# A change to a kernel

A Trainium2 kernel in raw Bass. Each change is traced through the code before it is run; then its result is given, and at the end why.

## The inputs

The reference program's inputs, by name, type and shape:

~~~text
x: float32 [1250, 1024]
src: int32 [20000]
dst: int32 [20000]
edge_weight: float32 [20000]
L0_gnn_qmask: float32 [50, 60, 2]
L0_gnn_W1: float32 [1024, 512]
L0_gnn_b1: float32 [512]
L0_gnn_gate_w: float32 [4, 1024, 1]
L0_gnn_gate_b: float32 [4, 1]
L1_gnn_bias: float32 [1024]
L2_gnn_W: float32 [1024, 1024]
L2_gnn_b: float32 [1024]
L3_gnn_W: float32 [1024, 1024]
L3_gnn_a: float32 [1, 2048]
~~~

## The kernel

This version passes the check below. Parts that the changes do not touch are left out, as marked.

~~~python
from contextlib import ExitStack
import concourse.bass as bass
from concourse import mybir
ALU = mybir.AluOpType
ACT = mybir.ActivationFunctionType
AX_X = mybir.AxisListType.X
F32 = mybir.dt.float32
F32R = mybir.dt.float32r
BF16 = mybir.dt.bfloat16
F16 = mybir.dt.float16
I32 = mybir.dt.int32
I16 = mybir.dt.int16
P = 128
D = 1024
HID = 512
GATES = 4
N = 1250
E = 20000
T = -(-N // P)
NP = T * P
KT = D // P
WT_TILES = KT
SPAN = 5
WINDOWS = N // SPAN
# ... lines 25 to 30 left out
EP = 125
EDGE_TILES = 2
EDGE_ROWS = E // EP // EDGE_TILES
SPARE = WINDOWS * EP - E
RING = 3
HALF_GROUP = PER_GROUP // 2
# ... lines 37 to 44 stand in the diff
HT = T // 2
BANK = 512
# ... lines 47 to 58 left out
KIB = 1024
def build_program(nc, x, src, dst, edge_weight, w1, b1, gate_w, gate_b, bias1, w2, b2, w3, att, out):
# ... lines 61 to 63 left out
    R_Y = base
    R_W = R_Y + 80 * KIB
    R_C = R_W + 64 * KIB
    R_X = R_C + T * NP * 2
    R_S = R_X + 32 * KIB
    places = [R_S]
    def at(name, shape, dtype, offset):
        return nc.alloc_sbuf_tensor_at(name, shape, dtype, offset=offset)
# ... lines 72 to 79 left out
    def sem(name):
        return ctx.enter_context(nc.semaphore(name))
    def sems(name, n):
        return [sem(f"{name}{i}") for i in range(n)]
    ps = ctx.enter_context(nc.psum_tensor("ps", [P, 8 * BANK], F32))
    x1_dram = nc.dram_tensor("x_after_0", (NP, D), F32).ap()
    x2_dram = nc.dram_tensor("x_after_1", (NP, D), F32).ap()
    x3_dram = nc.dram_tensor("x_after_2", (NP, D), F32).ap()
    count_dram = nc.dram_tensor("count_rows", (NP, NP), I16).ap()
    wt_dram = nc.dram_tensor("weight_rows", (NP, D), F32).ap()
    xin = [at(f"xin{b}", [P, D], F32, R_X + b * 4 * KIB) for b in range(2)]
    xres = [at(f"xres{b}", [P, D], F32, R_X + (8 + 4 * b) * KIB) for b in range(2)]
    hT_hi = [at(f"hT_hi{b}", [P, KT, P], F32R, R_X + (16 + 8 * b) * KIB) for b in range(2)]
    hT_lo = [at(f"hT_lo{b}", [P, KT, P], F32R, R_X + (20 + 8 * b) * KIB) for b in range(2)]
# ... lines 94 to 100 stand in the diff
    w_raw = at("w_raw", [P, KT, D], F32, R_Y + 32 * KIB)
    w_hi = at("w_hi", [P, KT, D], F32R, R_Y)
    w_lo = at("w_lo", [P, KT, D], F32R, R_Y + 32 * KIB)
    g = at("g", [P, T, HID], F32, R_Y)
    g_hi = at("g_hi", [P, T, HID], F32R, R_Y + 20 * KIB)
    g_lo = at("g_lo", [P, T, HID], F32R, R_Y + 40 * KIB)
# ... lines 107 to 134 left out
    def packed(place):
        o = [place]
        def build(name, shape, dtype):
            size = 4 if dtype in (F32, F32R, I32) else 2
            for n in shape[1:]:
                size *= n
            offset = o[0]
            o[0] += -(-size // 32) * 32
            assert o[0] <= R_C, name
            return at(name, shape, dtype, offset)
        return build
    build = packed(R_W)
    weights_sd = build("weights_sd", [P, KT, WEIGHT_GROUPS * GROUP_NODES], F32)
    left = [build(f"left{k}", [P, PER_GROUP, P], BF16) for k in range(RING)]
    right = [build(f"right{k}", [P, PER_GROUP, CELLS + 3 * WCELLS], BF16) for k in range(RING)]
    count_b = [build(f"count_b{b}", [P, T, P], BF16) for b in range(2)]
    row_ids = build("row_ids", [P, WINDOWS, 2], BF16)
    cell_ids = build("cell_ids", [P, WINDOWS, 2], BF16)
# ... lines 153 to 160 stand in the diff
    ew_rows = prep("ew_rows", [P, EDGE_TILES, EP], F32)
    dst_h = prep("dst_h", [P, EDGE_TILES, EP], F16)
# ... lines 163 to 165 left out
    firsts = prep("firsts", [P, WINDOWS], F32)
# ... lines 167 to 171 left out
    edges = prep("edges", [P, 5, WINDOWS], F32)
    here = prep("here", [P, WINDOWS], I32)
    src_i = prep("src_i", [P, WINDOWS], I32)
    low_i = prep("low_i", [P, WINDOWS], I32)
# ... lines 176 to 195 left out
    ones = small("ones", [P, P], F32)
# ... lines 197 to 207 left out
    gb = small("gb", [P, GATES], F32)
# ... lines 209 to 215 left out
    gb_col = small("gb_col", [P, 1], F32)
    consts_landed = sem("consts_landed")
    firsts_done = sem("firsts_done")
    consts_done = sem("consts_done")
    xin_landed = sems("xin_landed", 2)
# ... lines 221 to 225 left out
    h_transposed = sems("h_transposed", 2)
    hT_hi_ready = sem("hT_hi_ready")
    hT_lo_ready = sem("hT_lo_ready")
    product_ready = sems("product_ready", 2)
    product_read = sems("product_read", 2)
# ... lines 231 to 240 stand in the diff
    class Dense:
        def __init__(self, n):
            self.n = n
        def pairs(self, i):
# ... lines 245 to 252 stand in the diff
            return HT * (self.n - 1) + i
    dense = [Dense(n) for n in range(4)]
# ... lines 255 to 265 left out
    blend_chain = sem("blend_chain")
    picked_copied = sem("picked_copied")
    ids_chain = sem("ids_chain")
    ids_ready = sem("ids_ready")
# ... lines 270 to 279 left out
    count_stored = sems("count_stored", 2)
    weights_stored = sems("weights_stored", 2)
# ... lines 282 to 300 left out
    gw_landed = sem("gw_landed")
# ... lines 302 to 308 left out
    mask_hi_ready = sem("mask_hi_ready")
    mask_lo_ready = sem("mask_lo_ready")
# ... lines 311 to 319 stand in the diff
    cnt_used = sems("cnt_used", SLOTS)
# ... lines 321 to 326 left out
    agg_landed = sems("agg_landed", 2)
    agg_stored = sems("agg_stored", 2)
# ... lines 329 to 352 left out
    gat_landed = sems("gat_landed", 2)
    gat_added = sem("gat_added")
    gat_stored = sems("gat_stored", 2)
    al_copied = sem("al_copied")
    gb_chain = sem("gb_chain")
# ... lines 358 to 362 left out
    PRODUCT0 = [ps[:, (5 - b) * BANK:(6 - b) * BANK] for b in range(2)]
# ... lines 364 to 404 left out
        for half in range(2):
# ... lines 406 to 410 left out
    def scale_dve(dve, d, i, b):
# ... lines 412 to 418 left out
        nc.vector.tensor_scalar(c, q, -0.5, 1.5, ALU.mult, ALU.add).then_inc(ln_chain, 1)
# ... lines 420 to 430 left out
    def transposed_act(act, d, i, b):
        t = 2 * i + b
        act.wait_ge(h_transposed[b], d.pairs(i + 1))
        nc.scalar.activation(hT_hi[b][:, :, :].rearrange("p k m -> p (k m)"), TRANSPOSED,
                             ACT.Copy).then_inc(hT_hi_ready, 1)
    def transposed_dve(dve, d, i, b):
        t = 2 * i + b
        dve.wait_ge(hT_hi_ready, d.tiles(t + 1))
        nc.vector.tensor_tensor(hT_lo[b][:, :, :].rearrange("p k m -> p (k m)"), TRANSPOSED,
                                hT_hi[b][:, :, :].rearrange("p k m -> p (k m)").bitcast(F32),
                                ALU.subtract).then_inc(hT_lo_ready, 1)
    def transpose_pe(pe, d, i, b):
# ... lines 443 to 447 left out
        last.then_inc(h_transposed[b], 1)
    def product_pe(pe, d, i, b, first, transpose_next):
# ... lines 450 to 452 left out
        pe.wait_ge(product_read[b], d.pairs(i))
        for k in range(KT):
# ... lines 455 to 461 stand in the diff
                        last = nc.tensor.matmul(PRODUCT[d.n][b][:, half * BANK:(half + 1) * BANK], left[:, k, :],
                                                right[:, k, half * BANK:(half + 1) * BANK],
                                                start=(k == 0 and left is hT_hi[b] and right is hi),
                                                stop=(k == KT - 1 and left is hT_lo[b]))
        last.then_inc(product_ready[b], 1)
# ... lines 467 to 500 left out
    def dense_act(act, d, finish, nxt=None, late=None):
# ... lines 502 to 507 left out
        if nxt is not None:
# ... lines 509 to 515 stand in the diff
        finish(HT - 1, 0)
        if nxt is not None:
            split_act(act, nxt, range(KT // 2, KT))
# ... lines 519 to 529 left out
    def settled(eng, semaphore, value):
        eng.wait_ge(semaphore, value)
        eng.sem_inc(settles, 1)
    @block.sync
    def _(sp):
# ... lines 535 to 540 left out
        load_edges(ew_rows, edge_weight, ew_landed)
# ... lines 542 to 556 stand in the diff
            sp.sem_inc(gen_stored, 1)
            with sp.Fori(0, T) as a:
                with sp.Fori(0, GENERAL_CHUNKS) as c:
                    settled(sp, gen_used, a * GENERAL_CHUNKS + c + 1)
# ... lines 561 to 563 left out
                settled(sp, gen_row_ready, a + 1)
                sp.dma_start(count_dram[rows(a), :], count_row[0][:, :]).then_inc(gen_stored, 16)
                sp.dma_start(wt_dram[rows(a), :], weight_row[0][:, :]).then_inc(gen_stored, 16)
                settled(sp, gen_stored, 32 * (a + 1) + 1)
        for b in range(2):
            sp.wait_ge(weights_stored[b], 16 * WT_TILES // 2)
            sp.wait_ge(count_stored[b], 16 * HT)
        for b in range(2):
            sp.wait_ge(product_ready[b], HT)
        sp.wait_ge(built, 3)
        load_weights(sp, dense[1], wt_dram)
        with sp.Fori(0, GATES - 1) as r:
            settled(sp, gates_ready, T * (r + 1))
            sp.dma_start(gw[:, :], gate_w[bass.ds(r + 1, 1)].rearrange("k c a -> (k c a)").partition_broadcast(P)
                         ).then_inc(gw_landed, 16)
# ... lines 579 to 587 stand in the diff
        load_x1(0)
        sp.dma_start(row_all[:, :], bias1.partition_broadcast(P)).then_inc(bias1_landed, 16)
        sp.wait_ge(mask_used[SLOTS - 1], 2 * 2 * GATES)
# ... lines 591 to 601 left out
        sp.dma_start(row_all[:, :], b2.partition_broadcast(P)).then_inc(b2_landed, 16)
        for b in range(2):
            sp.wait_ge(product_ready[b], d.pairs(HT))
# ... lines 605 to 623 left out
        def load3(i, b):
            sp.dma_start(xres[b][:, :], x3_dram[rows(2 * i + b), :]).then_inc(gat_landed[b], 16)
        def store3(i, b):
            settled(sp, gat_added, 2 * i + b + 1)
            sp.dma_start(out[rows(2 * i + b), :], xres[b][:, :]).then_inc(gat_stored[b], 16)
# ... lines 629 to 637 left out
        for half in range(2):
            sp.wait_ge(gat_added, T + half)
            cols = slice(half * HID, (half + 1) * HID)
            sp.dma_start(out[(T - 1) * P:N, cols], xres[1][0:N - (T - 1) * P, cols]).then_inc(gat_stored[1], 16)
        sp.wait_ge(gat_stored[1], 16 * (HT + 1))
    @block.gpsimd
    def _(pool):
        nc.gpsimd.memset(ones[:, :], 1.0).then_inc(consts_done, 1)
        nc.gpsimd.memset(zeros[:, :], 0.0).then_inc(consts_done, 1)
        pool.wait_ge(consts_done, 1)
# ... lines 648 to 654 stand in the diff
                       allow_small_or_imprecise_dtypes=True).then_inc(firsts_done, 1)
        nc.gpsimd.iota(firsts[:, :], [[SPAN, WINDOWS]], base=0, channel_multiplier=0,
# ... lines 657 to 659 left out
        nc.gpsimd.memset(countT[:, :, N:NP], 0).then_inc(firsts_done, 1)
        pool.wait_ge(consts_done, 3)
        nc.gpsimd.tensor_copy(ident_b[:, :], ident[:, :]).then_inc(consts_done, 1)
# ... lines 663 to 670 left out
        nc.gpsimd.tensor_tensor(left_over[0], ew_whole, part[0], ALU.subtract).then_inc(parts_chain, 1)
        pool.wait_ge(parts_chain, 2)
        nc.gpsimd.tensor_copy(part[1], left_over[0]).then_inc(parts_chain, 1)
        pool.wait_ge(parts_chain, 3)
# ... lines 675 to 689 stand in the diff
            if a < WT_TILES:
                pool.wait_ge(weights_copied, a + 1)
                pool.dma_start(wt_dram[a * P:(a + 1) * P, :], weight_row[a % 2][:, :]).then_inc(weights_stored[a % 2], 16)
        pool.wait_ge(complete_ready, 1)
        whole = pool.value_load(complete[0:1, 0:1], min_val=0, max_val=1)
        with pool.If(whole == 0):
            for b in range(2):
                pool.wait_ge(count_stored[b], 16 * HT)
            nc.gpsimd.iota(iota_f[:, :], [[1, NP]], base=0, channel_multiplier=0,
# ... lines 699 to 701 left out
            with pool.Fori(0, T) as a:
                settled(pool, gen_copied, 2 * (a + 1) + 1)
# ... lines 704 to 732 stand in the diff
        def store1(i, b):
            t = 2 * i + b
            settled(pool, product_read[b], d.pairs(i + 1))
            nc.gpsimd.tensor_tensor(xres[b][:, :], xres[b][:, :], row_all[:, :], ALU.add).then_inc(res_added, 1)
            settled(pool, res_added, d.residuals(t + 1))
# ... lines 738 to 745 stand in the diff
                store1(i, b)
# ... lines 747 to 749 left out
        def load2(i, b):
            pool.dma_start(xres[b][:, :], x2_dram[rows(2 * i + b), :]).then_inc(agg_landed[b], 16)
        def store2(i, b):
            settled(pool, agg_read, 2 * GRP + 2 * i + b + 1)
            pool.dma_start(x3_dram[rows(2 * i + b), :], xres[b][:, :]).then_inc(agg_stored[b], 16)
# ... lines 755 to 761 left out
        for b in range(2):
            store2(HT - 1, b)
            pool.dma_start(att_all[b][:, :], att[0, b * D:(b + 1) * D].partition_broadcast(P)).then_inc(att_landed, 16)
        def sum_e(grp, s, first):
# ... lines 766 to 771 left out
            elif s < T - 1:
                nc.gpsimd.tensor_tensor(e_part[:, :], e_part[:, :], att_e[s][:, :], ALU.add).then_inc(e_summed, 1)
            else:
                if not first:
                    settled(pool, gat_ready, GRP * grp)
                nc.gpsimd.tensor_tensor(e_sum[:, :], e_part[:, :], att_e[s][:, :], ALU.add).then_inc(e_summed, 1)
# ... lines 778 to 781 left out
                sum_e(grp, s, False)
# ... lines 783 to 790 stand in the diff
            windows = CELL_SUMS[:, :, 0:HALF_GROUP * width].rearrange("p n (w c) -> p n w c", c=width)
            def moved(to, some, first, tiles):
                d0 = g * GROUP_NODES
                return nc.scalar.activation(
                    to[:, :, d0:d0 + GROUP_NODES].rearrange("p s (n w d) -> p n w s d", n=2, d=SPAN),
                    windows[:, :, :, first:first + tiles * SPAN].rearrange("p n w (s d) -> p n w s d", d=SPAN), ACT.Copy)
            moved(countT, windows, 0, T).then_inc(counts_copied, 1)
            if g < WEIGHT_GROUPS:
                moved(weights_sd, windows, CELLS, KT).then_inc(weights_taken, 1)
        def take_weight_rows(a):
            act.wait_ge(weights_transposed, a + 1)
            act.wait_ge(weights_stored[a % 2], 16 * (a // 2))
            nc.scalar.activation(weight_row[a % 2][:, :], ROWS, ACT.Copy).then_inc(weights_copied, 1)
        def take_count_rows(a):
            act.wait_ge(count_transposed, a + 1)
# ... lines 806 to 814 stand in the diff
            for a in tiles_behind(t, place, 1):
                if a < WT_TILES:
# ... lines 817 to 824 left out
        for k in range(KT):
# ... lines 826 to 849 stand in the diff
            place_act(t, 2)
            place_act(t, 3)
        with act.If(whole == 0):
            act.wait_ge(count_row_ready, T)
            for b in range(2):
                act.wait_ge(weights_stored[b], 16 * WT_TILES // 2)
            act.sem_inc(gen_copied, 1)
            act.sem_inc(gen_countT_ready, 1)
            with act.Fori(0, T) as a:
# ... lines 859 to 866 left out
                nc.scalar.activation(countT[:, :, bass.ds(a * P, P)], COUNT_T.rearrange("p (s n) -> p s n", n=P),
                                     ACT.Copy).then_inc(gen_countT_ready, 1)
# ... lines 869 to 885 left out
        def mask_hi_of(q, s):
            k = s % SLOTS
            act.wait_ge(mask_ready, T * q + s + 1)
            nc.scalar.activation(mask_hi[k][:, :], mask[k][:, :], ACT.Copy).then_inc(mask_hi_ready, 1)
        def half_act(q, r, h, split, last=False):
            for s in range(T):
# ... lines 892 to 912 left out
                if h == 1 and s >= HT:
                    t = s - HT
                    act.wait_ge(sum_read, HT * q - HT + t + 1)
                    act.wait_ge(mask_used[t % SLOTS], 2 * q + 1)
                    g_split(t)
                if h == 0 and 1 <= s < 1 + HT:
                    act.wait_ge(sum_read, HT * q - HT + s)
                    g_split(s - 1 + HT)
        act.wait_ge(dis_ready, 1)
        for n in range(2):
            act.wait_ge(product_read[n], 1)
            g_split(n)
        tanh(0, 0, 0, 0)
# ... lines 926 to 932 stand in the diff
            half_act(2 * r + 1, r, 1, True)
            half_act(2 * r + 2, r + 1, 0, True)
        half_act(2 * GATES - 1, GATES - 1, 1, False, last=True)
        transposed_act(act, dense[1], 0, 0)
        dense_act(act, dense[1], lambda i, b: None, dense[2])
        def y_act(d, i, b):
            t = 2 * i + b
            act.wait_ge(product_ready[b], d.pairs(i + 1))
# ... lines 941 to 943 left out
            else:
                nc.scalar.activation(y_all[:, bass.ds(t, 1), 0, :].rearrange("p a n -> p (a n)"), PRODUCT[d.n][b],
                                     ACT.Copy).then_inc(y_hi_ready, 1)
        def counts_act(grp, s, ring=cnt2):
            act.wait_ge(cnt_used[s % SLOTS], 2 * grp + s // SLOTS)
            nc.scalar.activation(ring[s % SLOTS][:, :], countT[:, s, bass.ds(grp * GC, GC)],
                                 ACT.Copy).then_inc(cnt_ready, 1)
        def first_counts():
            act.wait_ge(h_transposed[1], dense[2].pairs(HT))
# ... lines 953 to 977 left out
        def gat_take(m, j, cols=ALL, first=True):
            act.wait_ge(gat_ready, m + 1)
            if first:
                nc.scalar.activation(rden[:, j, 0:1], DEN[j][:, 0:1], ACT.Copy).then_inc(den_taken, 1)
            nc.scalar.activation(gat_sums[j][:, cols], AGG[j][:, cols], ACT.Copy).then_inc(gat_read, 1)
# ... lines 983 to 987 left out
        def attention_act(grp, steps, first, last):
            for s in steps:
# ... lines 990 to 994 left out
                if first and s == HT + 2:
                    act.wait_ge(al_spread, 2)
                    nc.scalar.activation(al_all[:, AL_FIRST * P:NP], TRANSPOSED[:, 0:NP - AL_FIRST * P],
                                         ACT.Copy).then_inc(al_all_ready, 1)
# ... lines 999 to 1003 left out
        def attention_start():
            act.wait_ge(al_spread, 1)
            nc.scalar.activation(al_all[:, 0:AL_FIRST * P], TRANSPOSED, ACT.Copy).then_inc(al_all_ready, 1)
# ... lines 1007 to 1015 left out
        for half in range(2):
            cols = slice(half * HID, (half + 1) * HID)
            gat_take(T - 1 + half, 1, cols, half == 0)
# ... lines 1019 to 1025 stand in the diff
            nc.vector.tensor_copy(row_last[0:EDGE_ROWS, :], dst_rows[0:EDGE_ROWS, :, EP - 1]).then_inc(dst_chain, 1)
            nc.vector.tensor_copy(dst_h[0:EDGE_ROWS, :, :], dst_rows[0:EDGE_ROWS, :, :]).then_inc(dst_chain, 1)
# ... lines 1028 to 1038 left out
        def blend_ends():
            dve.wait_ge(picked_copied, 2)
            nc.vector.tensor_tensor(here[0:EP, :], PICKED[0][0:EP, 0, :], firsts[0:EP, :], ALU.is_ge).then_inc(blend_chain, 1)
            dve.wait_ge(blend_chain, 1)
            for n in range(2):
                nc.vector.copy_predicated(edges[0:EP, n, :], here[0:EP, :], PICKED[n][0:EP, 0, :]).then_inc(blend_chain, 1)
        def name_cells():
            dve.wait_ge(blend_chain, 3)
            nc.vector.tensor_copy(src_i[0:EP, :], edges[0:EP, 1, :]).then_inc(ids_chain, 1)
            nc.vector.tensor_tensor(node[0:EP, :], edges[0:EP, 0, :], firsts[0:EP, :], ALU.subtract).then_inc(ids_chain, 1)
            dve.wait_ge(ids_chain, 2)
            nc.vector.tensor_scalar(low_i[0:EP, :], src_i[0:EP, :], P - 1, None, ALU.bitwise_and).then_inc(ids_chain, 1)
# ... lines 1051 to 1057 stand in the diff
            nc.vector.scalar_tensor_tensor(
                cell_ids[0:EP, :, :], node_out[0:EP, :].unsqueeze(2).to_broadcast([EP, WINDOWS, 2]), 1000.0,
                cell[0:EP, :].unsqueeze(2).to_broadcast([EP, WINDOWS, 2]), ALU.mult, ALU.add).then_inc(ids_ready, 1)
            nc.vector.reduce_sum(captured[0:EP, :], node_out[0:EP, :], AX_X).then_inc(captured_ready, 1)
        def blend_parts():
# ... lines 1063 to 1071 stand in the diff
        def cells(g):
            k = g % RING
            some = slice(g * PER_GROUP, (g + 1) * PER_GROUP)
            if g == 0:
                dve.wait_ge(ids_ready, 3)
# ... lines 1077 to 1107 left out
        def gates(t, count):
            if not isinstance(count, int) or count > 0:
                dve.wait_ge(gates_ready, count)
            if isinstance(count, int) and count < T:
                dve.wait_ge(product_read[t % 2], t // 2 + 1)
            nc.vector.tensor_tensor_reduce(gate_scratch[:, :], g[:, t, :], gw[:, 0:HID], 1.0, 0.0, ALU.mult, ALU.add,
                                           u[:, t:t + 1]).then_inc(u_ready, 1)
            dve.wait_ge(u_ready, count + 1)
            nc.vector.tensor_tensor_reduce(gate_scratch[:, :], g[:, t, :], gw[:, HID:2 * HID], 1.0, gb_col[:, 0:1], ALU.mult, ALU.add,
                                           v[:, t:t + 1]).then_inc(gates_ready, 1)
        def g_rest(t, done):
            dve.wait_ge(g_hi_ready, done + 1)
            nc.vector.scalar_tensor_tensor(g_lo[:, t, :], g[:, t, :], dis[:, 0, t:t + 1], g_hi[:, t, :].bitcast(F32),
                                           ALU.mult, ALU.subtract).then_inc(g_lo_ready, 1)
# ... lines 1122 to 1124 left out
        stats_dve(dve, d0, 0, 1)
        scale_dve(dve, d0, 0, 1)
# ... lines 1127 to 1145 stand in the diff
                blend_ends()
            if t + 1 < T:
# ... lines 1148 to 1153 stand in the diff
            if t == 1:
                judge()
# ... lines 1156 to 1178 stand in the diff
            dve.wait_ge(gen_consts, 2)
            with dve.Fori(0, T) as a:
                with dve.Fori(0, GENERAL_CHUNKS) as c:
# ... lines 1182 to 1187 left out
                    nc.vector.tensor_tensor(gen_rest[0:EP, 0, :], gen_ew[0:EP, :], gen_part[0:EP, 0, :],
                                            ALU.subtract).then_inc(gen_chain, 1)
# ... lines 1190 to 1192 left out
                    nc.vector.tensor_tensor(gen_rest[0:EP, 1, :], gen_rest[0:EP, 0, :], gen_part[0:EP, 1, :],
                                            ALU.subtract).then_inc(gen_chain, 1)
# ... lines 1195 to 1201 left out
                    for k in range(3):
                        last = nc.vector.tensor_tensor(dsel[0:EP, 1 + k], dsel[0:EP, 0],
                                                       gen_part[0:EP, k, :].unsqueeze(2).to_broadcast([EP, CHUNKS, P]),
# ... lines 1205 to 1207 left out
                        last = nc.vector.tensor_scalar(onehot[q][0:EP, :], iota_h[0:EP, :], ends[0:EP, 0, q:q + 1],
                                                       None, ALU.is_equal)
# ... lines 1210 to 1215 stand in the diff
        dve.wait_ge(norm_root_ready, 1)
        nc.vector.reciprocal(dis[:, :, :], norm_root[:, :, :]).then_inc(norm_chain, 1)
# ... lines 1218 to 1222 left out
        nc.vector.tensor_scalar(norm_step[:, :, :], norm_step[:, :, :], -0.5, 1.5, ALU.mult, ALU.add).then_inc(norm_chain, 1)
# ... lines 1224 to 1230 left out
        def mask_rest(q, s):
            k = s % SLOTS
            dve.wait_ge(mask_hi_ready, T * q + s + 1)
            nc.vector.tensor_tensor(mask_lo[k][:, :], mask[k][:, :], mask_hi[k][:, :].bitcast(F32), ALU.subtract).then_inc(mask_lo_ready, 1)
        def take_sums(q, h):
            for dd in range(HT):
# ... lines 1237 to 1241 left out
                nc.vector.scalar_tensor_tensor(g[:, t, :], SUMS[dd], dis[:, 0, t:t + 1], g[:, t, :],
                                               ALU.mult, ALU.add).then_inc(sum_read, 1)
        def half_dve(q, h, nxt, last=False):
            if nxt is not None:
                dve.wait_ge(gw_landed, 16 * (nxt + 1))
                if h == 1:
                    nc.vector.tensor_copy(gb_col[:, :], gb[:, bass.ds(nxt, 1)]).then_inc(gb_chain, 1)
            for s in range(T):
# ... lines 1250 to 1263 left out
                    if s == T - TANH_LEAD + 1:
                        scale_dve(dve, dense[1], 0, 1)
# ... lines 1266 to 1273 stand in the diff
                    continue
                if 1 <= s < 1 + HT:
                    t = s - 1 + (HT if h == 0 else 0)
                    if s == 1:
                        dve.wait_ge(sum_read, HT * q)
                        dve.wait_ge(gb_chain, nxt + 1)
# ... lines 1280 to 1287 left out
        g_rest(0, 0)
        mask_rest(0, 0)
# ... lines 1290 to 1296 stand in the diff
        half_dve(2 * GATES - 1, 1, None, last=True)
        transposed_dve(dve, dense[1], 0, 0)
        take_sums(2 * GATES - 1, 1)
        d1 = dense[1]
        def residual(i, b):
            dve.wait_ge(res_landed[b], 16 * d1.residual_pairs(i + 1))
            dve.wait_ge(product_ready[b], d1.pairs(i + 1))
            nc.vector.tensor_tensor(xres[b][:, :], PRODUCT[1][b], xres[b][:, :], ALU.add).then_inc(product_read[b], 1)
        dense_dve(dve, d1, residual, dense[2])
        d2 = dense[2]
        def y_rest(i, b):
            t = 2 * i + b
            dve.wait_ge(y_hi_ready, t + 1)
            nc.vector.scalar_tensor_tensor(y_all[:, bass.ds(t, 1), 1, :].rearrange("p a n -> p (a n)"), PRODUCT[2][b], dis[:, 1, bass.ds(t, 1)],
                                           y_all[:, bass.ds(t, 1), 0, :].rearrange("p a n -> p (a n)").bitcast(F32),
                                           ALU.mult, ALU.subtract).then_inc(product_read[b], 1)
        def self_loops():
            for t in range(T):
                nc.vector.tensor_tensor(countT[:, t, t * P:(t + 1) * P], countT[:, t, t * P:(t + 1) * P], ident[:, :],
                                        ALU.add).then_inc(loops_added, 1)
        dense_dve(dve, d2, y_rest, late=self_loops)
        def gcn_out(grp, j):
# ... lines 1319 to 1324 left out
            nc.vector.scalar_tensor_tensor(sums, sums, dis[:, 1, t:t + 1], row_all[:, :], ALU.mult, ALU.add).then_inc(agg_chain, 1)
            dve.wait_ge(agg_chain, t + 1)
            dve.wait_ge(agg_landed[j], 16 * (grp + 1))
            nc.vector.scalar_tensor_tensor(xres[j][:, :], sums, 0.0, xres[j][:, :], ALU.max, ALU.add).then_inc(agg_read, 1)
# ... lines 1329 to 1392 left out
        def elu_end(m, grp, j, cols=ALL):
# ... lines 1394 to 1399 left out
            nc.vector.tensor_tensor(xres[j][:, cols], elu_neg[j][:, cols], gat_sums[j][:, cols], ALU.add).then_inc(gat_added, 1)
# ... lines 1401 to 1434 left out
        for half in range(2):
            cols = slice(half * HID, (half + 1) * HID)
            elu_start(T - 1 + half, 1, cols, half == 0)
# ... lines 1438 to 1444 stand in the diff
            for t in range(EDGE_TILES):
# ... lines 1446 to 1463 left out
        def sum_captured():
            pe.wait_ge(captured_ready, 1)
            pe.wait_ge(blend_chain, 6)
            nc.tensor.matmul(MISSED, ones[0:EP, :], captured[0:EP, :], start=True, stop=True).then_inc(captured_summed, 1)
        def cells_pe(g):
            k = g % RING
            pe.wait_ge(cells_ready, g + 1)
            if g == 0:
                pe.wait_ge(blend_chain, 6)
# ... lines 1473 to 1494 left out
        def count_rows_pe(a):
            pe.wait_ge(count_b_ready, a + 1)
            pe.wait_ge(weights_copied, min(a + 1, WT_TILES))
# ... lines 1498 to 1516 left out
        def x1_pe(t):
            b = t % 2
            pe.wait_ge(hT_lo_ready, t + 1)
            pe.wait_ge(product_read[b], t // 2)
            if t == 1:
                pe.wait_ge(blend_chain, 3)
            if t + 1 < T:
                transpose_pe(pe, d0, (t + 1) // 2, (t + 1) % 2)
            for k in range(KT):
                if k % 2 == 0:
                    place_pe(t, k // 2)
                if t == 1 and k == KT // 2:
                    sum_captured()
                if t == T - 1 and k == KT // 2:
# ... lines 1531 to 1547 stand in the diff
        for t in range(T):
# ... lines 1549 to 1724 left out
~~~

## The check

Each version is built for the chip and then run in the instruction-level simulator with its race detector on. The run must end, and the outputs must be finite and agree with the reference within bounds. A version can fail by a data race, a semaphore race, a deadlock, NaN or inf, wrong values, a read of memory that it has not written, or a refusal by the build. The simulator fills memory that was never written with NaN and refuses most reads of bytes that still belong to an earlier tile. The race detector takes semaphore waits and drains, with what follows from them, as order. Queue order serves between TensorE's matmuls and transposes, except in the row-tile case below; on another engine it does not order a compute instruction's write after an earlier compute instruction's read, whatever the distance. It also counts as data races, when nothing orders them, two engines on one PSUM bank and 32-partition quadrant, reads included; two matmuls from different row tiles of one tiling mode into one bank and quadrant; and two Pool instructions in which different Q7 cores both read or both write the same 16 partitions, the cores being counted from each operand's start partition. A wait on an engine's compute instruction covers its earlier compute instructions. Most reads of SBUF or PSUM bytes last written under another tensor's name are refused, padding included.

## Change 1, to the kernel above

~~~diff
--- before.py
+++ after.py
@@ -37,8 +37,7 @@
 FIRST_STEP = 2
 PER_STEP = 4
 LEAD = 2
-BIAS_ROWS = 33
-POOL_LOW = (2, 5, 7)
+GATES_FROM = 4
 CHUNKS = 5
 GENERAL_CHUNKS = E // (EP * CHUNKS)
 HALF = NP // 2
@@ -94,7 +93,6 @@
     w1_raw = at("w1_raw", [P, KT, HID], F32, R_Y + 64 * KIB)
     w1_hi = at("w1_hi", [P, KT, HID], F32R, R_Y + 24 * KIB)
     w1_lo = at("w1_lo", [P, KT, HID], F32R, R_Y + 44 * KIB)
-    b1_raw = at("b1_raw", [P, HID], F32, R_Y + 20 * KIB)
     wt_raw = at("wt_raw", [P, KT, D], F32, R_W + 32 * KIB)
     wt_hi = at("wt_hi", [P, KT, D], F32R, R_W)
     wt_lo = at("wt_lo", [P, KT, D], F32R, R_W + 32 * KIB)
@@ -153,8 +151,7 @@
     ew_ids = build("ew_ids", [P, WINDOWS, 3, 2], BF16)
     iota_b = build("iota_b", [P, P], BF16)
     ident_b = build("ident_b", [P, P], BF16)
-    bias_r = build("bias_r", [P, HID], F32R)
-    ones_r = build("ones_r", [P, P], F32R)
+    b1_all = build("b1_all", [P, HID], F32)
     prep = packed(R_W)
     dst_rows = prep("dst_rows", [P, EDGE_TILES, EP], I32)
     src_rows = prep("src_rows", [P, EDGE_TILES, EP], I32)
@@ -231,10 +228,8 @@
     w_landed = sems("w_landed", 4)
     w_hi_ready = sem("w_hi_ready")
     w_lo_ready = sem("w_lo_ready")
-    w1_lo_pool = sem("w1_lo_pool")
-    bias_landed = sem("bias_landed")
-    bias_hi_ready = sem("bias_hi_ready")
-    bias_ready = sem("bias_ready")
+    copy_landed = sem("copy_landed")
+    first_stored = sem("first_stored")
     res_landed = sems("res_landed", 2)
     res_added = sem("res_added")
     stored = sems("stored", 2)
@@ -245,8 +240,6 @@
             return HT * self.n + i
         def tiles(self, t):
             return T * self.n + t
-        def weights_low(self, k):
-            return KT * self.n - len(POOL_LOW) + k
         def residuals(self, t):
             return T * (self.n - 1) + t
         def residual_pairs(self, i):
@@ -311,9 +304,7 @@
     mask_used = sems("mask_used", SLOTS)
     sum_ready = sem("sum_ready")
     sum_read = sem("sum_read")
-    half_landed = sems("half_landed", 4)
-    half_added = sem("half_added")
-    half_stored = sems("half_stored", 2)
+    half_stored = sems("half_stored", T)
     y_hi_ready = sem("y_hi_ready")
     loops_added = sem("loops_added")
     cnt_ready = sem("cnt_ready")
@@ -455,7 +446,7 @@
             if k == KT // 2 and transpose_next is not None:
                 transpose_next()
             if first:
-                pe.wait_ge(w_lo_ready, d.weights_low(k + 1))
+                pe.wait_ge(w_lo_ready, KT * d.n + k + 1)
             for left, rights in ((hT_hi[b], (hi, lo)), (hT_lo[b], (hi,))):
                 for half in range(2):
                     for right in rights:
@@ -509,7 +500,8 @@
             root_act(act, nxt, 0, 0)
         transposed_act(act, d, HT - 1, 1)
         if nxt is not None:
-            act.wait_ge(half_added, 2 * T)
+            for t in range(T):
+                act.wait_ge(half_stored[t], 16)
             split_act(act, nxt, range(2))
             h_act(act, nxt, 0, 0)
             split_act(act, nxt, range(2, KT // 2))
@@ -542,15 +534,16 @@
         for q in range(4):
             sp.dma_start(w1_raw[:, 2 * q:2 * q + 2, :], w1[2 * q * P:(2 * q + 2) * P, :].rearrange("(k p) n -> p k n", p=P)
                          ).then_inc(w_landed[q], 16)
-        sp.wait_ge(consts_done, 5)
-        for row in (0, BIAS_ROWS - 1):
-            sp.dma_start(b1_raw[row:row + 1, :], b1.rearrange("(a n) -> a n", a=1)).then_inc(bias_landed, 16)
+        sp.dma_start(b1_all[:, :], b1.partition_broadcast(P)).then_inc(consts_landed, 16)
         sp.dma_start(gb[:, :], gate_b.rearrange("k a -> (k a)").partition_broadcast(P)).then_inc(consts_landed, 16)
         sp.dma_start(gw[:, :], gate_w[0].rearrange("c a -> (c a)").partition_broadcast(P)).then_inc(gw_landed, 16)
         for t in range(2, T):
             n = min(P, N - t * P)
             sp.wait_ge(h_transposed[t % 2], t // 2)
             sp.dma_start(xin[t % 2][0:n, :], x[t * P:t * P + n, :]).then_inc(xin_landed[t % 2], 16)
+            sp.dma_start(x1_dram[(t - 2) * P:(t - 1) * P, :], x[(t - 2) * P:(t - 1) * P, :]).then_inc(copy_landed, 16)
+        sp.dma_start(x1_dram[(T - 2) * P:N, :], x[(T - 2) * P:N, :]).then_inc(copy_landed, 16)
+        sp.dma_start(x1_dram[N:NP, :], x[0:NP - N, :]).then_inc(copy_landed, 16)
         sp.wait_ge(complete_ready, 1)
         whole = sp.value_load(complete[0:1, 0:1], min_val=0, max_val=1)
         with sp.If(whole == 0):
@@ -579,9 +572,9 @@
         d = dense[1]
         def load_x1(i):
             for b in range(2):
-                settled(sp, half_stored[b], 16 * (HT + i + 1))
-                if not isinstance(i, int) or i > 0:
-                    settled(sp, h_transposed[b], d.pairs(i))
+                sp.wait_ge(half_stored[2 * i + b], 16)
+                if i > 0:
+                    sp.wait_ge(h_transposed[b], d.pairs(i))
                 sp.dma_start(xin[b][:, :], x1_dram[rows(2 * i + b), :]).then_inc(xin_landed[b], 16)
         for b in range(2):
             sp.wait_ge(h_transposed[b], d.pairs(0))
@@ -648,7 +641,6 @@
         nc.gpsimd.affine_select(out=ident[:, :], in_=ones[:, :], pattern=[[-1, P]], compare_op=ALU.is_equal, fill=0.0,
                                 base=0, channel_multiplier=1).then_inc(consts_done, 1)
         nc.gpsimd.memset(ones_b[:, :], 1.0).then_inc(consts_done, 1)
-        nc.gpsimd.memset(b1_raw[0:BIAS_ROWS, :], 0.0).then_inc(consts_done, 1)
         nc.gpsimd.iota(firsts_h[:, :], [[SPAN, WINDOWS]], base=0, channel_multiplier=0,
                        allow_small_or_imprecise_dtypes=True).then_inc(firsts_done, 1)
         nc.gpsimd.iota(row_no[:, :, :], [[EDGE_ROWS, EDGE_TILES], [-1, 2]], base=0, channel_multiplier=1,
@@ -675,15 +667,6 @@
         nc.gpsimd.tensor_tensor(left_over[1], left_over[0], part[1], ALU.subtract).then_inc(parts_chain, 1)
         pool.wait_ge(parts_chain, 4)
         nc.gpsimd.tensor_copy(part[2], left_over[1]).then_inc(parts_chain, 1)
-        for k in POOL_LOW:
-            pool.wait_ge(w_hi_ready, k + 1)
-            nc.gpsimd.tensor_tensor(w1_lo[:, k, :], w1_raw[:, k, :], w1_hi[:, k, :].bitcast(F32),
-                                    ALU.subtract).then_inc(w1_lo_pool, 1)
-        pool.wait_ge(bias_hi_ready, 2)
-        pool.wait_ge(w1_lo_pool, len(POOL_LOW))
-        low_row = slice(BIAS_ROWS - 1, BIAS_ROWS)
-        nc.gpsimd.tensor_tensor(bias_r[low_row, :], b1_raw[low_row, :], bias_r[low_row, :].bitcast(F32),
-                                ALU.subtract).then_inc(bias_ready, 1)
         for a in range(T):
             pool.wait_ge(count_row_ready, a + 1)
             pool.dma_start(count_dram[a * P:(a + 1) * P, :], count_row[a % 2][:, :]).then_inc(count_stored[a % 2], 16)
@@ -704,29 +687,14 @@
                 nc.gpsimd.tensor_copy(count_row[0][:, :], count_f[:, :]).then_inc(gen_row_ready, 1)
             pool.wait_ge(gen_stored, 32 * T + 1)
         pool.sem_inc(built, 1)
-        half = [xres[c % 2][:, c // 2 * HID:(c // 2 + 1) * HID] for c in range(4)]
-        def load_half(m):
-            t = m % T
-            n = min(P, N - t * P)
-            pool.dma_start(half[m % 4][0:n, :], x[t * P:t * P + n, m // T * HID:(m // T + 1) * HID]).then_inc(half_landed[m % 4], 16)
-        for b in range(2):
-            pool.wait_ge(weights_stored[b], 16 * WT_TILES // 2)
-        for m in range(4):
-            load_half(m)
-        for m in range(2 * T):
-            t = m % T
-            pool.wait_ge(half_landed[m % 4], 16 * (m // 4 + 1))
-            if m < T:
-                pool.wait_ge(product_read[t % 2], t // 2 + 1)
-            else:
-                pool.wait_ge(sum_read, T * (GATES - 1) + t + 1)
-            nc.gpsimd.tensor_tensor(half[m % 4], half[m % 4], g[:, t, :], ALU.add).then_inc(half_added, 1)
-            pool.wait_ge(half_added, m + 1)
-            pool.dma_start(x1_dram[t * P:(t + 1) * P, m // T * HID:(m // T + 1) * HID], half[m % 4]).then_inc(half_stored[m % 2], 16)
-            if m >= 1:
-                pool.wait_ge(half_stored[(m - 1) % 2], 16 * ((m - 1) // 2 + 1))
-                if m + 3 < 2 * T:
-                    load_half(m + 3)
+        pool.wait_ge(copy_landed, 16 * T)
+        for t in range(T):
+            pool.wait_ge(product_read[t % 2], t // 2 + 1)
+            pool.dma_start(x1_dram[t * P:(t + 1) * P, 0:HID], g[:, t, :], accum_op=ALU.add).then_inc(first_stored, 16)
+        pool.wait_ge(first_stored, 16 * T)
+        for t in range(T):
+            pool.wait_ge(sum_read, T * (GATES - 1) + t + 1)
+            pool.dma_start(x1_dram[t * P:(t + 1) * P, HID:D], g[:, t, :], accum_op=ALU.add).then_inc(half_stored[t], 16)
         d = dense[1]
         def load1(i, b):
             pool.dma_start(xres[b][:, :], x1_dram[rows(2 * i + b), :]).then_inc(res_landed[b], 16)
@@ -738,8 +706,9 @@
             pool.dma_start(x2_dram[rows(t), :], xres[b][:, :]).then_inc(stored[b], 16)
             settled(pool, stored[b], 16 * d.residual_pairs(i + 1))
         pool.wait_ge(bias1_landed, 16)
+        for t in range(T):
+            pool.wait_ge(half_stored[t], 16)
         for b in range(2):
-            pool.wait_ge(half_stored[b], 16 * T)
             load1(0, b)
         with pool.Fori(0, HT - 1) as i:
             for b in range(2):
@@ -783,8 +752,6 @@
     @block.scalar
     def _(act):
         d = dense[0]
-        act.wait_ge(consts_done, 1)
-        nc.scalar.activation(ones_r[0:BIAS_ROWS, :], ones[0:BIAS_ROWS, :], ACT.Copy).then_inc(bias_hi_ready, 1)
         def take_cells(g):
             act.wait_ge(cells_used, g + 1)
             width = CELLS + WCELLS
@@ -806,9 +773,6 @@
             act.wait_ge(count_stored[a % 2], 16 * (a // 2))
             nc.scalar.activation(count_row[a % 2][:, :], COUNT_ROWS, ACT.Copy,
                                  accum_out=deg[:, a:a + 1]).then_inc(count_row_ready, 1)
-        def take_x1(t):
-            act.wait_ge(product_ready[t % 2], t // 2 + 1)
-            nc.scalar.activation(g[:, t, :], PRODUCT0[t % 2], ACT.Copy).then_inc(product_read[t % 2], 1)
         def place_act(t, place):
             for n in groups_at(t, place, 0):
                 take_cells(n)
@@ -826,24 +790,30 @@
             if k % 2 == 0:
                 act.wait_ge(w_landed[k // 2], 16)
             nc.scalar.activation(w1_hi[:, k, :], w1_raw[:, k, :], ACT.Copy).then_inc(w_hi_ready, 1)
-        act.wait_ge(bias_landed, 32)
-        nc.scalar.activation(bias_r[0:BIAS_ROWS, :], b1_raw[0:BIAS_ROWS, :], ACT.Copy).then_inc(bias_hi_ready, 1)
         act.wait_ge(ends_picked, 2)
         for n in range(2):
             nc.scalar.activation(edges[0:EP, n, :], PICKED[n][0:EP, 1, :], ACT.Copy).then_inc(picked_copied, 1)
         act.wait_ge(parts_picked, 3)
         for n in range(2, 5):
             nc.scalar.activation(edges[0:EP, n, :], PICKED[n][0:EP, 1, :], ACT.Copy).then_inc(picked_copied, 1)
+        def widen_rows():
+            act.wait_ge(ids_chain, 3)
+            nc.scalar.activation(row_ids[0:EP, :, :], low_i[0:EP, :].unsqueeze(2).to_broadcast([EP, WINDOWS, 2]), ACT.Copy).then_inc(ids_ready, 1)
+        def widen_parts():
+            act.wait_ge(blend_chain, 6)
+            nc.scalar.activation(ew_ids[0:EP, :, :, :], edges[0:EP, 2:5, :].rearrange("p n w -> p w n").unsqueeze(3).to_broadcast([EP, WINDOWS, 3, 2]),
+                                 ACT.Copy).then_inc(ids_ready, 1)
         for t in range(T):
             if t + 1 < T:
                 transposed_act(act, d, (t + 1) // 2, (t + 1) % 2)
             place_act(t, 0)
-            if t > 0:
-                take_x1(t - 1)
             place_act(t, 1)
             if t + 2 < T:
                 root_act(act, d, (t + 2) // 2, t % 2)
                 h_act(act, d, (t + 2) // 2, t % 2)
+            if t == 0:
+                widen_rows()
+                widen_parts()
             if t == FIRST_STEP:
                 act.wait_ge(complete_ready, 1)
                 whole = act.value_load(complete[0:1, 0:1], min_val=0, max_val=1)
@@ -926,7 +896,7 @@
         act.wait_ge(count_stored[0], 16 * HT)
         tanh(0, 0, 0, 1)
         mask_hi_of(0, 0)
-        take_x1(T - 1)
+        act.wait_ge(product_ready[1], HT)
         tanh(0, 0, 0, 2)
         half_act(0, 0, 0, False)
         with act.Fori(0, GATES - 1) as r:
@@ -1019,7 +989,7 @@
             elu_act(T - 1 + half, 1, cols)
     @block.vector
     def _(dve):
-        dve.wait_ge(consts_done, 6)
+        dve.wait_ge(consts_done, 5)
         d0 = dense[0]
         def rows_before():
             dve.wait_ge(dst_landed, 16)
@@ -1051,7 +1021,6 @@
             nc.vector.tensor_scalar(tile_i[0:EP, :], src_i[0:EP, :], 7, None, ALU.logical_shift_right).then_inc(ids_chain, 1)
             nc.vector.tensor_scalar(node_in[0:EP, :], node[0:EP, :], 0.0, SPAN - 1.0, ALU.max, ALU.min).then_inc(ids_chain, 1)
             dve.wait_ge(ids_chain, 5)
-            nc.vector.tensor_copy(row_ids[0:EP, :, :], low_i[0:EP, :].unsqueeze(2).to_broadcast([EP, WINDOWS, 2])).then_inc(ids_ready, 1)
             nc.vector.tensor_tensor(node_out[0:EP, :], node[0:EP, :], node_in[0:EP, :], ALU.not_equal).then_inc(ids_chain, 1)
             nc.vector.scalar_tensor_tensor(cell[0:EP, :], tile_i[0:EP, :], float(SPAN), node_in[0:EP, :], ALU.mult, ALU.add).then_inc(ids_chain, 1)
             dve.wait_ge(ids_chain, 7)
@@ -1063,9 +1032,11 @@
             dve.wait_ge(picked_copied, 5)
             for n in range(2, 5):
                 nc.vector.copy_predicated(edges[0:EP, n, :], here[0:EP, :], PICKED[n][0:EP, 0, :]).then_inc(blend_chain, 1)
-            dve.wait_ge(blend_chain, 6)
-            nc.vector.tensor_copy(ew_ids[0:EP, :, :, :], edges[0:EP, 2:5, :].rearrange("p n w -> p w n").unsqueeze(3).to_broadcast([EP, WINDOWS, 3, 2])
-                                  ).then_inc(ids_ready, 1)
+        def x1_dve(t):
+            if t == 0:
+                dve.wait_ge(consts_landed, 32)
+            dve.wait_ge(product_ready[t % 2], t // 2 + 1)
+            nc.vector.tensor_tensor(g[:, t, :], PRODUCT0[t % 2], b1_all[:, :], ALU.add).then_inc(product_read[t % 2], 1)
         def judge():
             dve.wait_ge(captured_summed, 1)
             nc.vector.tensor_scalar(complete[:, :], MISSED, float(SPARE), None, ALU.is_equal).then_inc(complete_ready, 1)
@@ -1127,19 +1098,14 @@
         pick_rows()
         transposed_dve(dve, d0, 0, 0)
         for k in range(KT):
-            if k not in POOL_LOW:
-                dve.wait_ge(w_hi_ready, k + 1)
-                nc.vector.tensor_tensor(w1_lo[:, k, :], w1_raw[:, k, :], w1_hi[:, k, :].bitcast(F32),
-                                        ALU.subtract).then_inc(w_lo_ready, 1)
+            dve.wait_ge(w_hi_ready, k + 1)
+            nc.vector.tensor_tensor(w1_lo[:, k, :], w1_raw[:, k, :], w1_hi[:, k, :].bitcast(F32),
+                                    ALU.subtract).then_inc(w_lo_ready, 1)
         for t in range(T):
             if t != FIRST_STEP:
                 place_dve(t, 0)
-            if t == T - 2:
-                gates(2, 2)
             if t != FIRST_STEP:
                 place_dve(t, 1)
-            if t == T - 2:
-                gates(3, 3)
             if t + 2 < T:
                 stats_dve(dve, d0, (t + 2) // 2, t % 2)
             if t == 0:
@@ -1148,6 +1114,8 @@
                 transposed_dve(dve, d0, (t + 1) // 2, (t + 1) % 2)
             if t + 2 < T:
                 scale_dve(dve, d0, (t + 2) // 2, t % 2)
+            if t > 0:
+                x1_dve(t - 1)
             if t == 0:
                 name_cells()
                 blend_parts()
@@ -1156,23 +1124,19 @@
             if t == FIRST_STEP:
                 dve.wait_ge(complete_ready, 1)
                 whole = dve.value_load(complete[0:1, 0:1], min_val=0, max_val=1)
-            if t == T - 2:
-                gates(4, 4)
             if t == FIRST_STEP:
                 place_dve(t, 0)
                 place_dve(t, 1)
+            if t == GATES_FROM:
+                dve.wait_ge(gw_landed, 16)
+                nc.vector.tensor_copy(gb_col[:, :], gb[:, 0:1]).then_inc(gb_chain, 1)
+                dve.wait_ge(gb_chain, 1)
+            if t >= GATES_FROM:
+                gates(t - GATES_FROM, t - GATES_FROM)
             place_dve(t, 2)
             place_dve(t, 3)
-            if t == T - 3:
-                dve.wait_ge(gw_landed, 16)
-                dve.wait_ge(consts_landed, 16)
-                nc.vector.tensor_copy(gb_col[:, :], gb[:, 0:1]).then_inc(gb_chain, 1)
-                dve.wait_ge(gb_chain, 1)
-                gates(0, 0)
-                gates(1, 1)
             if t == T - 1:
-                gates(5, 5)
-                gates(6, 6)
+                gates(T - GATES_FROM, T - GATES_FROM)
         with dve.If(whole == 0):
             dsel = sel
             STEPS = 8
@@ -1210,6 +1174,7 @@
                     last.then_inc(gen_ready, 1)
             dve.wait_ge(gen_copied, 2 * T + 1)
             dve.wait_ge(gen_countT_ready, T + 1)
+        x1_dve(T - 1)
         dve.wait_ge(count_row_ready, T)
         nc.vector.tensor_scalar(norm[:, 0, :], deg[:, :], 1.0, None, ALU.max).then_inc(norm_chain, 1)
         nc.vector.tensor_scalar(norm[:, 1, :], deg[:, :], 1.0, None, ALU.add).then_inc(norm_chain, 1)
@@ -1266,8 +1231,8 @@
                 if s == 0 and not (isinstance(q, int) and q == 0):
                     take_sums(q - 1, 1 - h)
                 if isinstance(q, int) and q == 0:
-                    if s < T - 7:
-                        gates(s + 7, s + 7)
+                    if s + T - GATES_FROM + 1 < T:
+                        gates(s + T - GATES_FROM + 1, s + T - GATES_FROM + 1)
                     if s + 2 < T:
                         g_rest(s + 2, s + 2)
                 if nxt is None:
@@ -1290,7 +1255,7 @@
         mask_of(0, 0, 1)
         g_rest(1, 1)
         half_dve(0, 0, None)
-        dve.wait_ge(half_added, T)
+        dve.wait_ge(first_stored, 16 * T)
         with dve.Fori(0, GATES - 1) as r:
             half_dve(2 * r + 1, 1, r + 1)
             half_dve(2 * r + 2, 0, r + 1)
@@ -1438,7 +1403,7 @@
             elu_end(T - 1 + half, GROUPS - 1, 1, cols)
     @block.tensor
     def _(pe):
-        pe.wait_ge(consts_done, 6)
+        pe.wait_ge(consts_done, 5)
         d0 = dense[0]
         def sum_rows_below():
             pe.wait_ge(rows_below_ready, EDGE_TILES)
@@ -1531,17 +1496,11 @@
                     pe.wait_ge(product_read[0], HT)
                     spread_u(0, 0)
                 if t == 0:
-                    below = len([n for n in POOL_LOW if n < k])
-                    if k in POOL_LOW:
-                        pe.wait_ge(w1_lo_pool, below + 1)
-                    else:
-                        pe.wait_ge(w_lo_ready, k - below + 1)
+                    pe.wait_ge(w_lo_ready, k + 1)
                 nc.tensor.matmul(PRODUCT0[b], hT_hi[b][:, k, :], w1_hi[:, k, :], start=(k == 0), stop=False)
                 nc.tensor.matmul(PRODUCT0[b], hT_hi[b][:, k, :], w1_lo[:, k, :], start=False, stop=False)
-                nc.tensor.matmul(PRODUCT0[b], hT_lo[b][:, k, :], w1_hi[:, k, :], start=False, stop=False)
-            if t == 0:
-                pe.wait_ge(bias_ready, 1)
-            nc.tensor.matmul(PRODUCT0[b], ones_r[0:BIAS_ROWS, :], bias_r[0:BIAS_ROWS, :], start=False, stop=True).then_inc(product_ready[b], 1)
+                last = nc.tensor.matmul(PRODUCT0[b], hT_lo[b][:, k, :], w1_hi[:, k, :], start=False, stop=(k == KT - 1))
+            last.then_inc(product_ready[b], 1)
         transpose_pe(pe, d0, 0, 0)
         sum_rows_below()
         pick_edges()
~~~

### Trace

1. The hunks, in order:
   - Constants: `BIAS_ROWS` and `POOL_LOW` go; `GATES_FROM = 4` comes.
   - SBUF: `b1_raw`, `bias_r`, `ones_r` go; `b1_all` [P,512] F32 comes in the R_W packing.
   - Semaphores: eleven go (four w1/bias, `half_landed` x4, `half_added`, `half_stored` x2). Twelve come (`copy_landed`, `first_stored`, `half_stored` x10).
   - `product_pe`: waits `KT * d.n + k + 1`.
   - `dense_act`: waits on ten `half_stored`.
   - SP: broadcast of b1, copies x to `x1_dram`, new waits in `load_x1`.
   - Pool: one memset, w1 low parts, bias row and half-tile adds go; accumulating DMAs from `g` come.
   - ACT: `ones_r`, bias split, `take_x1` go; `widen_rows` and `widen_parts` come.
   - DVE: `x1_dve`, all eight `w1_lo`, rescheduled `gates`, new `first_stored` wait.
   - PE: `consts_done` 5, uniform `w_lo_ready`, no bias matmul.

2. Constant count. The Pool increments are ones, zeros, ident, ones_b, ident_b = 5. Both DVE and PE wait for 5. `pool.wait_ge(consts_done, 3)` before `ident_b` is met by ident, its third instruction. Closed.

3. Low weights. DVE now gives eight increments of `w_lo_ready` in layer 0. PE at t=0 waits k+1, so 1, 5, 8 for k = 0, 4, 7. Later layers wait 8n+k+1, which agrees with eight from layer 0. The accumulation opens with `start` at k=0 and closes with the hT_lo matmul at k=7; `last` then carries `product_ready`.

4. Bias. b1 and gb bring `consts_landed` to 32, and `x1_dve(0)` waits 32, the full total of both DMAs. The add takes one PSUM input, PRODUCT0, and one SBUF input, with its fp32 output to `g`. DVE may do this. `b1_all` is broadcast to 128 partitions, so every row is written before its read.

5. Can PE and DVE wait on each other? PE at t waits `product_read[b] >= t//2`. At t=2 this needs x1_dve(0), which DVE runs in trip 1. Before it, trip 1 has `transposed_dve` of tile 2, fed by the transpose that PE issues at the start of x1_pe(1), which waits only for count 0. Middle, t=5: tile 3's read sits in DVE trip 4, and needs PE only as far as trip 4. Last, t=9: PE waits `product_read[0] >= 5` at k=4, given by x1_dve(8) in trip 9. Before it stand `place_dve(9, 0)` and `place_dve(9, 1)`, with PE places 0 and 1 at k=0 and 2. x1_dve(9) follows the loop. No cycle appears.

6. Gates. Trips 4..9 run gates 0..5; trip 9 ends with gates(6,6). In the first half `s + 7 < 10` gives 7, 8, 9 at s = 0, 1, 2. Counts 0..9 are contiguous. Each waits for its `product_read`: gates(9) needs [1] at 5, met by x1_dve(9). `gb_col` is written in trip 4 after `gw_landed`; the earlier `consts_landed` 32 covers gb. By place 2 of trip 9 there are six `u_ready`, against five before the change, so an unseen wait in `spread_u` is not made later.

7. Widening on ACT. At t=0 ACT does `transposed_act`, root and h first, all that DVE needs before `name_cells`. `widen_rows` waits `ids_chain` 3: src_i, node, low_i. `widen_parts` waits `blend_chain` 6; `blend_parts` needs `picked_copied` 5, already issued before the loop. ACT and DVE both increment `ids_ready`; the reader waits for the whole total 3. No subset can satisfy it.

8. `g` now comes from DVE. ACT waits `dis_ready`, which depends on the `norm_chain` instructions issued after x1_dve(9). By the check's rule a wait on an engine's compute instruction covers its earlier compute instructions, so all ten tiles are covered for `g_split`.

9. DRAM copies. For t=2..9 the copied tiles are 0..7; then rows 1024..1249 and 1250..1279 (from x rows 0..29). That is ten DMAs, 160 increments, and Pool waits 160. Padding is finite and the ranges are disjoint. The shared semaphore is waited for only at its full sum, which avoids the Trainium skill's "Why a DMA increments its semaphore by 16" hazard.

10. Accumulation. Pool issues ten adds into columns 0..511, each after its `product_read`, then waits 160. The second set writes columns 512..1023 after `sum_read` 31..40; eight halves of five give 40. The Trainium skill's page "DMA: Bandwidth & Descriptors" assigns accumulation to GpSimd's DGE and asks for a wait beside any other access of the same bytes. The copy wait supplies it, and no two adds overlap. Is `g` overwritten under the first set? DVE waits `first_stored` 160 before the first `take_sums`, in q=1. Under the second set? `w_hi` at R_Y overlays `g` (20 KiB), and ACT waits for all ten `half_stored` before `split_act`. Both are ordered.

11. Readers of `x1_dram`. Pool waits all ten before `load1`. SP waits `half_stored[2i+b]`. This list index needs a Python integer; the printed call is `load_x1(0)`, and the others are in lines left out. The former `isinstance` test hints at a possible Fori, but no printed line shows one.

12. Lifetime of `b1_all`. It lies in R_W, later covered by `wt_raw` or `wt_hi`. SP waits `product_ready` 5, which precedes x1_dve(9), and `built` 3. Pool gives one of the three increments; the other two are in lines left out. If one is DVE's, after its norm steps, the read is covered. The printed lines do not settle it, so it stays a risk rather than a finding.

13. Removed Pool waits on `weights_stored`. They guarded the xres half loads, which no longer exist. The next xres write is `load1`, far behind. Semaphores grow by one; R_W shrinks by 512 bytes.

14. Weighing. No printed line yields a certain fault. The riskiest access is the accumulating DMA out of `g`, closed by `dve.wait_ge(first_stored, 16 * T)` and the `half_stored` waits. The residual doubts are a race on `b1_all` and a dynamic index in `load_x1`, both resting on unseen lines. The forecast is a pass.

Verdict before the run: it passes the check (chance of passing: 62 in 100).

### Result

The version failed with a data race.

~~~text
RaceCondition: Single-core race (core 0)
WRITE(wt_raw_60) without proper synchronization with prior op READ(b1_all_154) which is DVE instruction #294, but this WRITE is only synchronized with DVE instructions through #285. The current op is SDMA packets on HWDGE queue of SP (qSPDynamicHW) engines 0,1,2,3,4,5,6,7,8,9,10,11,12,13,14,15 (#33 on engine 0).
Prior Instruction I-2808 : DVE TensorTensor wait:S[product_ready1]>=5 out=[dt.float32@g_66_set+4608:[[5120, 128], [1, 512]]] in=[dt.float32@ps_set+2048:[[4096, 128], [1, 512]], dt.float32@b1_all_154_set:[[512, 128], [1, 512]]] op=AluOpType.add  update:S[product_read1]++1
Current Instruction I-339 :  SP DMACopy out=[dt.float32@wt_raw_60_set+6144:[[8192, 128], [1024, 2], [1, 1024]]] in=[dt.float32@weight_rows_set+786432:[[1024, 128], [131072, 2], [1, 1024]]] queue=qSPDynamicHW mode=Copy oob_is_err=True cce_op=AluOpType.bypass single_packet=False ant_dge_precooked=True  update:S[w_landed3]+=16
~~~

## Trying a fix

Step 12 named this risk: DVE #294, `x1_dve(T - 1)`, reads `b1_all`, while SP's `product_ready` wait at 5 and `built` at 3 order its `wt_raw` load only through #285. A repair can make SP wait for the read itself, `product_read` at `HT`.

~~~diff
--- before.py
+++ after.py
@@ -563,5 +563,5 @@
             sp.wait_ge(count_stored[b], 16 * HT)
         for b in range(2):
-            sp.wait_ge(product_ready[b], HT)
+            sp.wait_ge(product_read[b], HT)
         sp.wait_ge(built, 3)
         load_weights(sp, dense[1], wt_dram)
~~~

Each `product_read` comes from an `x1_dve` that has read `b1_all` and itself waited for `product_ready`, so the old order on the matmuls remains. Both counts reach 5 before layer 1, whose increments follow them. `x1_dve(9)` waits for nothing that SP issues after this point in the printed lines, so no cycle appears. The remaining risk is a second fault that this race hid, likely over `xres` or a left-out PSUM use. Chance of passing: 82 in 100.

The patched version passed the check.

The pass confirms that the patched wait closes the race, and no second fault showed in the simulator; the patched version was not run on a chip. The patch cures the fault: each `product_read` increment comes from the add that reads `b1_all`. It gives up the chance for the `wt_raw` loads to overlap the last add, and all of the change stays.

## Why change 1 failed

The rule that decides the case is in the stated check: an overwrite needs an order after the earlier read. The Trainium skill's page "Trainium Architecture — The Big Picture" also calls unsynchronized access between engines to the same memory a real hazard.

Before the change, PE read the bias from `bias_r`. That matmul itself carried the `product_ready` increment, so SP's wait covered the read.

On a chip, tile 9 could take weight bytes as bias. Whether the timing ever does so is not run.

The trace in hindsight. Step 12 reached the place and left it open: "SP waits `product_ready` 5, which precedes x1_dve(9), and `built` 3." The first half already says that the wait is the reader's precondition and not its completion. The step then supposed that a `built` increment might come from DVE after its norm steps. The lines that give the other two increments are left out, but the message settles the point: SP is ordered only through DVE #285, and the add is #294. Step 14 set the risk aside as resting on unseen lines, wrongly took the accumulating DMA out of `g` for the riskiest access, and forecast a pass.

The printed code shows the change of reader. The bias matmul, with `.then_inc(product_ready[b], 1)`, gives way to `x1_dve`, with `.then_inc(product_read[t % 2], 1)`, while SP still waits on `product_ready`. No printed wait on SP's path before `load_weights` names DVE's last add.

Step 5 says that x1_pe(1) "waits only for count 0" before its transpose. It also waits `hT_lo_ready` 2 and `blend_chain` 3, both given by DVE in trip 0 or earlier, so no cycle follows.

The other doubt, a dynamic index in `load_x1`, is unchanged in the patched version, which passed.

To carry over. When a change moves the last read of a buffer from one engine to another, check that the buffer's reuse is ordered after the new reader's completion, by a wait on an increment of that reader or of something ordered after it. A wait on the semaphore that only releases the reader does not give that order.
